# A change to a kernel

A Trainium2 kernel in raw Bass. Each change is traced through the code before it is run; then its result is given, and at the end why.

## The inputs

From the reference program:

~~~python
kernel_name = 'mk_adj_resnorm_d2_adj_r2_6ed1b0'
~~~

The reference program's inputs, by name, type and shape:

~~~text
x: float32 [8, 1024, 128]
adj: int32 [1024, 1024]
L0_gnn_W: float32 [128, 128]
L0_gnn_a: float32 [256, 1]
L1_gnn_wq: float32 [128, 128]
L1_gnn_bq: float32 [128]
L1_gnn_wk: float32 [128, 128]
L1_gnn_bk: float32 [128]
L1_gnn_wv: float32 [128, 128]
L1_gnn_bv: float32 [128]
L1_gnn_wo: float32 [128, 128]
L1_gnn_bo: float32 [128]
~~~

## The kernel

This version passes the check below. Parts that the changes do not touch are left out, as marked.

~~~python
import concourse.bass as bass
from concourse import mybir
from contextlib import ExitStack
F32 = mybir.dt.float32
BF16 = mybir.dt.bfloat16
F8 = mybir.dt.float8e4
F32R = mybir.dt.float32r
I32 = mybir.dt.int32
ACT = mybir.ActivationFunctionType
ALU = mybir.AluOpType
AX = mybir.AxisListType
B, N, F = 8, 1024, 128
H, D = 4, 32
P = 128
T = N // P
HALF = 512
NH = N // HALF
U = H * T
SQ = 32
EPS = 1e-5
SLOPE = 0.2
# ... lines 22 to 35 stand in the diff
class Chain:
    def __init__(self, engine, sem, start):
        self.engine, self.sem, self.at = engine, sem, start
    def __call__(self, instruction):
        instruction.then_inc(self.sem, 1)
# ... lines 41 to 44 left out
        self.before, self.total = {}, 0
# ... lines 46 to 49 left out
PREP0 = Steps("x_in*1 xT xT_out h h_out s2 s2_out")
NORM = " stats aggr eps pow norm store*1"
TILE0 = Steps("in*2 xT xT_out s1 s1_out z lrelu bias e max neg exp pT pT_out agg rec y" + NORM)
PREP1 = Steps("x_in*1 xT xT_out k k_out v v_out")
HEAD = Steps("s e max some neg exp pT pT_out agg least rec rec_some o")
TILE1 = Steps("in*2 xT xT_out q q_out bias " + " ".join(f"head{h}_{n}" for h in range(H) for n in HEAD.before)
              + " oT oT_out proj y bo" + NORM)
BATCH_STEPS = PREP0.total + T * TILE0.total + PREP1.total + T * TILE1.total
def build(nc, x, adj, W, a, wq, bq, wk, bk, wv, bv, wo, bo, ident_in, out):
    ctx = ExitStack()
    with ctx:
        def sb(name, shape, dt):
            return ctx.enter_context(nc.sbuf_tensor(name, shape, dt))
        def sem(name):
            return ctx.enter_context(nc.semaphore(name))
        ident = sb("ident", [P, P], F32)
        ident16 = sb("ident16", [P, P], BF16)
        ones16 = sb("ones16", [P, P], BF16)
        w_t = sb("w_t", [P, 5, P], F32)
        w_aug = sb("w_aug", [P, F + 2], F32)
        mean_of = sb("mean_of", [P, P], F32)
# ... lines 71 to 80 left out
        xnat = sb("xnat", [P, T, F], F32)
        xT = sb("xT", [P, N], F32)
        haug = sb("haug", [P, T, F + 1], F32)
        hsum = sb("hsum", [P, F], F32)
        hmean = sb("hmean", [P, F], F32)
        s12 = sb("s12", [P, T, 2], F32)
        e_s2 = sb("e_s2", [P, T], F32)
        e_s2s = sb("e_s2s", [P, T], F32)
        p0 = sb("p0", [P, T, N], F32)
        adj_in = p0[:, :, :].bitcast(I32)
        y0 = sb("y0", [P, T, F], F32)
        e_s1 = y0[:, :, :].rearrange("p t c -> p (t c)")
        rec0 = sb("rec0", [P, T], F32)
        x1 = sb("x1", [P, T, F], F32)
        x1T = xT
        x1_flat = x1[:, :, :].rearrange("p t c -> p (t c)")
        qk = sb("qk", [P, 4, N], F32R)
        q_st = sb("q_st", [P, H, N], F32R)
        k_st = sb("k_st", [P, H, N], F32R)
        v_nat = x1T[:, :].rearrange("p (t c) -> p t c", c=F)
# ... lines 101 to 114 left out
        y1 = sb("y1", [P, T, F], F32)
        y1_flat = y1[:, :, :].rearrange("p t c -> p (t c)")
        stats = sb("stats", [P, 2, T, 6], F32)
        lnw = sb("lnw", [P, 2, 6, T], F32)
# ... lines 119 to 125 left out
        col = sb("col", [P, 8], F32)
        ps_s = [ctx.enter_context(nc.psum_tensor(f"ps_s{i}", [P, N], F32)) for i in range(2)]
        ps_o = [ctx.enter_context(nc.psum_tensor(f"ps_o{i}", [P, HALF], F32)) for i in range(2)]
        ps_ac = ctx.enter_context(nc.psum_tensor("ps_ac", [P, HALF], F32))
        ps_b = ctx.enter_context(nc.psum_tensor("ps_b", [P, HALF], F32))
# ... lines 131 to 141 left out
        a_job = sem("a_job")
        a_evac = sem("a_evac")
        e_ready = sem("e_ready")
        hsum_ready = sem("hsum_ready")
        p0_raw = sem("p0_raw")
        p0_ready = sem("p0_ready")
        p0_by_dve = sem("p0_by_dve")
        y0_job = sem("y0_job")
        y0_evac = sem("y0_evac")
# ... lines 151 to 156 stand in the diff
        x1T_evac = sem("x1T_evac")
        qk_hi = sem("qk_hi")
        qk_lo = sem("qk_lo")
        v_evac = sem("v_evac")
        v_ready = sem("v_ready")
# ... lines 162 to 171 left out
        y1_evac = sem("y1_evac")
        out_ready = sem("out_ready")
# ... lines 174 to 177 left out
        s12_chain = sem("s12_chain")
# ... lines 179 to 182 left out
        out_v = out.rearrange("b (p t) f -> b p t f", t=T)
        g_adj, g_z, g_e = adj_in[:, 0, :], p0[:, 1, :], p0[:, 2, :]
        g_bias, g_p, g_pT = p0[:, 3, :], p0[:, 4, :], p0[:, 5, :]
        g_x, g_xT, g_qT, g_o = y1[:, 0, :], y1[:, 1, :], y1[:, 2, :], y1[:, 3, :]
        g_oT, g_y, g_wa2 = y1[:, 4, :], y1[:, 5, :], y1[:, 6, :]
        g_h, g_s2, g_kT, g_v = y0, x1_flat, num, v_nat
        block = ctx.enter_context(nc.Block())
        def mask_bank(nt):
            return ps_s[nt % 2][:, (nt // 2 % 2) * HALF:(nt // 2 % 2 + 1) * HALF].bitcast(BF16)
        def first_batch(b):
            return isinstance(b, int) and b == 0
        def last_batch(b):
# ... lines 195 to 202 stand in the diff
            return T * (b - 1) + tiles
        def unit(b, k):
            return b * U + k + 1
        def y1_count(b, j=0):
            return 1 + 2 * b + j
# ... lines 208 to 214 left out
        def _(sync):
            nc.sync.dma_start(ident[:, :], ident_in).then_inc(loaded, 16)
# ... lines 217 to 224 left out
            nc.sync.dma_start(xnat[:, :, :], x_v[0]).then_inc(x_loaded, 16)
# ... lines 226 to 228 left out
            def held(count):
                return count if isinstance(count, int) else sync.snap(count)
            def load_x(b):
                rows = x_v[held(b)]
                sync.wait_ge(x_lonely, held(T * b))
                nc.sync.dma_start(xnat[:, :, :], rows).then_inc(x_loaded, 16)
            def stack(b, h, wait_scores=True):
                rows = slice(h * D, (h + 1) * D)
                parts, used = held(2 * NH * (b + 1)), held(unit(b - 1, T * (h + 1) - 1))
                if h == 0:
                    sync.wait_ge(qk_lo, parts)
                if wait_scores:
                    sync.wait_ge(s_ready, used)
                for r in range(4):
                    at = slice(r * D, (r + 1) * D)
# ... lines 244 to 250 stand in the diff
                if more_b:
                    for h in range(H):
                        stack(b + 1, h)
                if more_x:
                    load_x(b + 3)
                store(b)
            def general_path():
                adj_t = adj.rearrange("(p t) m -> p t m", t=T)
                with sync.Fori(0, B) as b:
                    xb, ob = x_v[b], out_v[b]
                    sync.wait_ge(turn, 1 + b * BATCH_STEPS)
                    nc.sync.dma_start(xnat[:, :, :], xb).then_inc(turn, 16)
                    with sync.Fori(0, T) as t:
# ... lines 264 to 267 left out
                        nc.sync.dma_start(out_v[b, :, t, :], g_y).then_inc(turn, 16)
                    sync.wait_ge(turn, prep1(b))
                    nc.sync.dma_start(xnat[:, :, :], ob).then_inc(turn, 16)
                    with sync.Fori(0, T) as t:
                        sync.wait_ge(turn, tile1(b, t))
                        nc.sync.dma_start(g_adj, adj_t[:, t, :]).then_inc(turn, 16)
                        nc.sync.dma_start(g_x, out_v[b, :, t, :]).then_inc(turn, 16)
                        sync.wait_ge(turn, tile1(b, t) + TILE1.before["store"])
                        nc.sync.dma_start(out_v[b, :, t, :], g_y).then_inc(turn, 16)
                sync.wait_ge(turn, 1 + B * BATCH_STEPS)
# ... lines 278 to 286 left out
            sync.wait_ge(out_stored, 1 + 16 * B)
# ... lines 288 to 292 left out
        def _(pe):
            mm, tr = nc.tensor.matmul, nc.tensor.transpose
            def setup():
# ... lines 296 to 301 left out
                mm(ps_ac[:, 0:2], w_t[:, 0, :], a12[:, :], start=True, stop=True).then_inc(set_pe, 1)
            def setup_mask(nt):
                pe.wait_ge(set_dve, 2 + nt + 1)
                if nt >= 4:
                    pe.wait_ge(mask_ready, nt - 3)
                for mt in range(T):
                    last = tr(mask_bank(nt)[:, mt * P:(mt + 1) * P], adj01[:, nt, mt:N:T], ident16[:, :])
                last.then_inc(mask_job, 1)
            def setup_degrees():
                pe.wait_ge(mask_ready, T)
                for nt in range(T):
                    for mt in range(T):
                        last = mm(ps_s[1][:, nt:nt + 1], mask01[:, mt, nt * P:(nt + 1) * P],
                                  ones16[:, 0:1], start=mt == 0, stop=mt == T - 1)
                last.then_inc(degrees_job, 1)
            def setup_degree_rows():
                for c in range(NH):
                    for mt in range(T):
# ... lines 320 to 352 stand in the diff
                lo, hi = H_JOBS[j]
                if i < 2:
                    pe.wait_ge(p0_ready, masked_by_pool(b, T // 2 * (i + 1)))
                    if isinstance(b, int) and b < 2:
                        pe.wait_ge(p0_by_dve, T // 2 * b + T // 4 * (i + 1))
                if i == 0:
                    if bank_free is not None:
                        pe.wait_ge(v_evac, bank_free)
# ... lines 361 to 398 stand in the diff
                h, c, pair = k // T, k // GROUP % NH, k % GROUP
                if k % T == 0:
                    pe.wait_ge(stacked[h], 16 * 8 * (b + 1))
                if isinstance(b, int) and b == 0 and k < S_BUF:
# ... lines 403 to 406 left out
                for i in range(2):
                    t = 2 * pair + i
                    o = ps_s[k % S_BUF][:, i * HALF:(i + 1) * HALF]
                    mm(o, k_st[:, h, t * P:(t + 1) * P], q_st[:, h, c * HALF:(c + 1) * HALF], start=True, stop=False)
                    last = mm(o, masked_diag[:, :], mask_off[:, t, c * HALF:(c + 1) * HALF], start=False, stop=True)
                last.then_inc(s_ready, 1)
            def values(b, k):
# ... lines 414 to 416 left out
                if pair == 0 and not (isinstance(b, int) and b == 0 and g < 2):
                    pe.wait_ge(o_evac, G * b + g - 1)
                pe.wait_ge(p_ready, unit(b, k))
                for i in range(2):
                    for part in (p_hi, p_lo):
                        last = mm(ps_o[g % 2][:, :], vaug[:, h, 2 * pair + i, :],
                                  part[:, k % P_BUF, i * HALF:(i + 1) * HALF],
# ... lines 424 to 433 stand in the diff
                    t = 4 * j + i
                    last = mm(c_bank(b, j)[:, i * P:(i + 1) * P], oT[:, t * P:(t + 1) * P], w_t[:, 4, :],
                              start=True, stop=True)
                last.then_inc(c_job, 1)
            def body(b, now, stage_a, stage_b, after):
                first = isinstance(b, int) and b < 0
                for s in range(TURN, TURN + U):
                    k = s + 2
                    if now and k < U:
                        scores(b, k)
                    elif after and k >= U:
# ... lines 445 to 481 stand in the diff
            for c in range(NH):
                a_s1(0, c)
# ... lines 484 to 496 stand in the diff
            body(B - 2, True, False, True, True)
            body(B - 1, True, False, False, False)
            pe.wait_ge(end_chain, 4)
            mm(ps_b[0:1, 0:1], safe[:, 3:4], safe[:, 2:3], start=True, stop=True).then_inc(safe_sum, 1)
            def g_x_prep(steps, base):
                pe.wait_ge(turn, base + steps.before["xT"])
                for t in range(T):
                    last = tr(ps_s[0][:, t * P:(t + 1) * P], xnat[:, t, :], ident[:, :])
                last.then_inc(turn, 1)
            def g_tile_start(steps, base):
                pe.wait_ge(turn, base + steps.before["xT"])
                tr(ps_b[:, 0:P], g_x, ident[:, :]).then_inc(turn, 1)
            def g_rows(base, steps, name, rhs, width):
                pe.wait_ge(turn, base + steps.before[name + "pT"])
                for m in range(T):
                    last = tr(ps_s[1][:, m * P:(m + 1) * P], g_p[:, m * P:(m + 1) * P], ident[:, :])
                last.then_inc(turn, 1)
                pe.wait_ge(turn, base + steps.before[name + "agg"])
                for m in range(T):
                    last = mm(ps_b[:, 0:width], g_pT[:, m * P:(m + 1) * P], rhs(m), start=m == 0, stop=m == T - 1)
                last.then_inc(turn, 1)
            def general_path():
                with pe.Fori(0, B) as b:
# ... lines 520 to 532 left out
                    with pe.Fori(0, T) as t:
# ... lines 534 to 536 left out
                        mm(ps_b[:, 0:1], g_xT, w_aug[:, F:F + 1], start=True, stop=True).then_inc(turn, 1)
# ... lines 538 to 550 left out
                    with pe.Fori(0, T) as t:
# ... lines 552 to 554 left out
                        mm(ps_b[:, 0:P], w_t[:, 1, :], g_xT, start=True, stop=True).then_inc(turn, 1)
                        for h in range(H):
                            rows = slice(h * D, (h + 1) * D)
# ... lines 558 to 564 left out
                        tr(ps_b[:, 0:P], g_o, ident[:, :]).then_inc(turn, 1)
                        pe.wait_ge(turn, base + TILE1.before["proj"])
                        mm(ps_b[:, 0:P], g_oT, w_t[:, 4, :], start=True, stop=True).then_inc(turn, 1)
# ... lines 568 to 572 left out
        def _(act):
            def setup():
                act.wait_ge(set_pe, 1)
                nc.scalar.copy(w_t[:, 0:4, :], ps_b[:, :].rearrange("p (i o) -> p i o", o=P)).then_inc(set_act, 1)
                nc.scalar.copy(w_t[:, 4, :], ps_ac[:, 0:P]).then_inc(set_act, 1)
            def setup_mask(nt):
                act.wait_ge(mask_job, nt + 1)
                nc.scalar.activation(mask01[:, :, nt * P:(nt + 1) * P],
                                     mask_bank(nt).rearrange("p (m n) -> p m n", n=P),
                                     ACT.Identity, saturate=False).then_inc(mask_ready, 1)
            def a_xT(b, j):
# ... lines 584 to 597 stand in the diff
                act.wait_ge(a_evac, A_JOBS * b + 2 + len(H_JOBS))
                if not (isinstance(b, int) and b == 0):
                    act.wait_ge(p0_raw, T * b)
                nc.scalar.activation(e_s2[:, :], s12[:, :, 1], ACT.Exp)
                nc.scalar.activation(e_s2s[:, :], s12[:, :, 1], ACT.Exp, scale=SLOPE).then_inc(e_ready, 1)
            def a_s1(b, c):
# ... lines 604 to 629 stand in the diff
                if not (start and k < 2):
                    act.wait_ge(p_ready, unit(b, k - 2))
                nc.scalar.activation(pr[:, k % 2, :], ps_s[k % S_BUF][:, :], ACT.Exp, scale=float(D) ** -0.5)
                if not (start and k < P_BUF):
                    act.wait_ge(pv_done, unit(b, k - P_BUF))
                nc.scalar.activation(p_hi[:, k % P_BUF, :], ps_s[k % S_BUF][:, :], ACT.Exp,
                                     scale=float(D) ** -0.5).then_inc(p_hi_ready, 1)
            def group_out(b, g):
                h, c = g // NH, g % NH
                rows, cols = slice(h % 2 * 2 * D, (h % 2 + 1) * 2 * D), slice(c * HALF, (c + 1) * HALF)
                act.wait_ge(pv_done, unit(b, GROUP * (g + 1) - 1))
                if g % 4 == 0 and not (isinstance(b, int) and b == 0):
                    act.wait_ge(den_used, 2 * b - 1 + h // 2)
                nc.scalar.copy(low_den[rows, h // 2, cols], ps_o[g % 2][2 * D:4 * D, :]).then_inc(o_den, 1)
            def body(b, now, stage_a, stage_b, after):
                for s in range(TURN, TURN + U):
                    k = s + 1
                    if now and k < U:
                        exp_unit(b, k)
                    elif after and k >= U:
                        exp_unit(b + 1, k - U)
                    if s % GROUP == 1:
                        g = s // GROUP - 1
                        if now and g < G:
                            group_out(b, g)
                        elif after and g >= G:
                            group_out(b + 1, g - G)
                    if stage_a:
# ... lines 658 to 663 left out
                        if s == 14:
                            a_h(b + 2, 2)
                            a_exp(b + 2)
                        if s in (15, 16):
# ... lines 668 to 673 stand in the diff
                        if 19 <= s < 23:
                            b_qk(b + 1, s - 19)
                        if s in (25, 26, 27):
                            b_v(b + 1, s - 25)
# ... lines 678 to 682 left out
            for j in range(len(H_JOBS)):
# ... lines 684 to 686 left out
            for c in range(NH):
                a_s1(0, c)
                setup_mask(len(H_JOBS) + c)
            for nt in range(len(H_JOBS) + NH, T):
                setup_mask(nt)
            a_mean(0)
# ... lines 693 to 697 left out
            def g_step(steps, base, name, dst, src, **bias):
                act.wait_ge(turn, base + steps.before[name])
                if bias:
                    nc.scalar.activation(dst, src, ACT.Identity, **bias).then_inc(turn, 1)
                else:
                    nc.scalar.copy(dst, src).then_inc(turn, 1)
            def g_exp(steps, base, name, scale):
                act.wait_ge(turn, base + steps.before[name + "exp"])
                nc.scalar.activation(g_p, g_e, ACT.Exp, bias=col[:, 1:2], scale=scale,
                                     accum_out=col[:, 2:3]).then_inc(turn, 1)
# ... lines 708 to 734 left out
        def _(dve):
            v = nc.vector
            def setup():
# ... lines 738 to 741 left out
                v.memset(den_min[:, :], 1.0).then_inc(y1_evac, 1)
# ... lines 743 to 748 left out
                v.tensor_copy(ident16[:, :], ident[:, :]).then_inc(set_dve, 1)
                dve.wait_ge(set_pe, 2)
                v.tensor_copy(w_aug[:, F:F + 2], ps_ac[:, 0:2]).then_inc(set_dve, 1)
# ... lines 752 to 769 left out
            def mask_weights(b, t):
                dve.wait_ge(mask_ready, T)
                dve.wait_ge(p0_raw, T * b + t + 1)
                v.tensor_tensor(p0[:, t, :], p0[:, t, :], mask01[:, t, :], ALU.mult).then_inc(p0_by_dve, 1)
            def a_hsum(b):
                dve.wait_ge(a_evac, A_JOBS * b + 2 + len(H_JOBS))
                v.tensor_reduce(hsum[:, :], haug[:, :, 0:F].rearrange("p t c -> p c t"), AX.X,
                                ALU.add).then_inc(hsum_ready, 1)
            def a_guard(b):
                link = Chain(dve, s12_chain, 2 * b)
                link(v.tensor_tensor(s12_max[:, :, :], s12_max[:, :, :], s12[:, :, :], ALU.max))
                link(v.scalar_tensor_tensor(out=s12_max[:, :, :], in0=s12[:, :, :], scalar=-1.0,
                                            in1=s12_max[:, :, :], op0=ALU.mult, op1=ALU.max))
            def a_weights(b, t):
                if t == 0:
                    dve.wait_ge(a_evac, A_JOBS * (b + 1) - 1)
                    dve.wait_ge(e_ready, b + 1)
                v.tensor_scalar(p0[:, t, :], e_s1, e_s2[:, t:t + 1], e_s2s[:, t:t + 1],
                                ALU.mult, ALU.max).then_inc(p0_raw, 1)
            def a_lonely(b, t):
                if t == 0:
                    dve.wait_ge(a_evac, A_JOBS * (b + 1))
                    dve.wait_ge(p0_raw, T * (b + 1))
                v.scalar_tensor_tensor(out=y0[:, t, :], in0=hmean[:, :], scalar=lonely[:, t:t + 1],
# ... lines 794 to 800 stand in the diff
                link(v.reciprocal(rec0[:, lo:hi], rec0[:, lo:hi]))
                dve.wait_ge(x_lonely, T * b + hi)
                for i, t in enumerate(range(lo, hi)):
                    last = v.scalar_tensor_tensor(out=y0[:, t, :], in0=sums[:, i, 0:F], scalar=rec0[:, t:t + 1],
                                                  in1=y0[:, t, :], op0=ALU.mult, op1=ALU.add)
                last.then_inc(y0_evac, 1)
                dve.wait_ge(y0_evac, len(H_JOBS) * b + j + 1)
                for t in range(lo, hi):
                    last = v.bn_stats(stats[:, 0, t, :], y0[:, t, :])
                last.then_inc(stats_ready[0], 1)
            def ln_squares(b, layer):
                dve.wait_ge(stats_ready[layer], (len(H_JOBS), 2)[layer] * (b + 1))
                link = Chain(dve, ln_chain[layer], LN_LINKS * b)
                even, odd = stats[:, layer, :, 0:3], stats[:, layer, :, 3:6]
                w = lnw[:, layer]
                v.tensor_tensor(w[:, 0, :], even[:, :, 1], odd[:, :, 1], ALU.add)
                v.tensor_tensor(w[:, 2, :], even[:, :, 2], odd[:, :, 2], ALU.add)
                link(v.tensor_tensor(w[:, 1, :], even[:, :, 1], odd[:, :, 1], ALU.subtract))
                v.scalar_tensor_tensor(out=w[:, 3, :], in0=w[:, 1, :], scalar=0.25, in1=w[:, 1, :],
                                       op0=ALU.mult, op1=ALU.mult).then_inc(ln_chain[layer], 1)
            def ln_variance(b, layer):
# ... lines 822 to 859 stand in the diff
                v.tensor_tensor(p_lo[:, k % P_BUF, :], pr[:, k % 2, :], p_hi[:, k % P_BUF, :],
                                ALU.subtract).then_inc(p_ready, 1)
            def group_out(b, g):
                rows, cols = slice(g // NH * D, (g // NH + 1) * D), slice(g % NH * HALF, (g % NH + 1) * HALF)
                h = g // NH
                if g == 0 and not (isinstance(b, int) and b == 0):
                    dve.wait_ge(oT_ready, b)
                dve.wait_ge(o_den, G * b + g + 1)
                v.tensor_tensor(num[rows, cols], ps_o[g % 2][0:D, :], low_den[h % 2 * 2 * D:(h % 2 * 2 + 1) * D, h // 2, cols],
                                ALU.add).then_inc(o_evac, 1)
            def den_squares(b, i):
# ... lines 871 to 874 left out
                for h in range(2 * i, 2 * i + 2):
                    rows = slice((h % 2 * 2 + 1) * D, (h % 2 * 2 + 2) * D)
                    last = v.tensor_tensor(den_sq[h * D:(h + 1) * D, :], oT[rows, 0:N:SQ], lonely_sq[rows, :], ALU.add)
# ... lines 878 to 888 left out
            def batch_out(b):
                dve.wait_ge(o_evac, G * (b + 1))
                v.tensor_tensor(oT[:, :], num[:, :], oT[:, :], ALU.mult).then_inc(oT_ready, 1)
            def y1_rows(b, j):
# ... lines 893 to 897 left out
                v.tensor_tensor(y1[:, ts, :], c_bank(b, j)[:, :].rearrange("p (t c) -> p t c", c=F),
                                x1res[:, ts, :], ALU.add).then_inc(y1_evac, 1)
                dve.wait_ge(y1_evac, y1_count(b, j + 1))
# ... lines 901 to 903 left out
            def body(b, now, stage_a, stage_b, after):
                first = isinstance(b, int) and b < 0
                for s in range(TURN, TURN + U):
                    if now and s < U:
                        low_part(b, s)
                    elif after and s >= U:
                        low_part(b + 1, s - U)
                    if s % GROUP == 2:
                        g = s // GROUP - 1
                        if now and g < G:
                            group_out(b, g)
                        elif after and g >= G:
# ... lines 916 to 924 left out
                    if stage_b:
                        if s == 12:
                            ln_squares(b + 1, 0)
                        if s == 13:
# ... lines 929 to 951 stand in the diff
                            den_squares(b, 0)
                        if s == 35:
                            den_squares(b, 1)
                        if s == 36:
# ... lines 956 to 969 stand in the diff
            a_guard(0)
            for t in range(T):
                a_weights(0, t)
            for t in range(1, T, 2):
# ... lines 974 to 978 left out
            for j in range(len(H_JOBS)):
                y0_rows(0, j)
            body(-1, False, True, True, True)
            with dve.Fori(0, B - 2) as b:
                body(b, True, True, True, True)
            body(B - 2, True, False, True, True)
            body(B - 1, True, False, False, False)
# ... lines 986 to 995 left out
            v.tensor_scalar(general[0:1, 0:1], ps_b[0:1, 0:1], float(P), None, ALU.not_equal).then_inc(turn, 1)
# ... lines 997 to 1002 left out
            def g_norm(steps, base):
# ... lines 1004 to 1007 left out
                v.bn_aggr(col[:, 5:7], stats[:, 0, 0, :]).then_inc(turn, 1)
                g_step(steps, base, "eps")
                v.tensor_scalar(col[:, 7:8], col[:, 6:7], EPS, None, ALU.add).then_inc(turn, 1)
                g_step(steps, base, "norm")
                v.tensor_scalar(g_y, g_y, col[:, 5:6], col[:, 7:8], ALU.subtract, ALU.mult).then_inc(turn, 1)
            def g_max(steps, base, name, scale):
                g_step(steps, base, name + "max")
                v.tensor_reduce(col[:, 0:1], g_e, AX.X, ALU.max).then_inc(turn, 1)
                if name:
                    g_step(steps, base, name + "some")
                    v.tensor_scalar(col[:, 3:4], col[:, 0:1], 0.5 * MASKED, None, ALU.is_gt).then_inc(turn, 1)
                g_step(steps, base, name + "neg")
                if name:
                    v.scalar_tensor_tensor(out=col[:, 1:2], in0=col[:, 0:1], scalar=-scale, in1=col[:, 3:4],
                                           op0=ALU.mult, op1=ALU.mult).then_inc(turn, 1)
                else:
                    v.tensor_scalar(col[:, 1:2], col[:, 0:1], -scale, None, ALU.mult).then_inc(turn, 1)
            def g_layer0_tile(b, t):
                base = tile0(b, t)
                g_step(TILE0, base, "z")
                v.tensor_scalar(g_z, g_s2, col[:, 4:5], None, ALU.add).then_inc(turn, 1)
# ... lines 1029 to 1032 left out
                v.tensor_scalar(by_tile(g_bias), in_tiles(g_adj), 1.0, 1e9, ALU.subtract, ALU.mult).then_inc(turn, 1)
# ... lines 1034 to 1037 left out
                v.reciprocal(col[:, 2:3], col[:, 2:3]).then_inc(turn, 1)
                g_step(TILE0, base, "y")
                v.scalar_tensor_tensor(out=g_y, in0=ps_b[:, 0:F], scalar=col[:, 2:3], in1=g_x,
                                       op0=ALU.mult, op1=ALU.add).then_inc(turn, 1)
                g_norm(TILE0, base)
            def g_layer1_tile(b, t):
                base = tile1(b, t)
                g_step(TILE1, base, "bias")
                v.tensor_scalar(by_tile(g_bias), in_tiles(g_adj), 0.0, MASKED, ALU.is_equal, ALU.mult).then_inc(turn, 1)
                for h in range(H):
# ... lines 1048 to 1052 left out
                    v.tensor_scalar(col[:, 2:3], col[:, 2:3], 0.5, None, ALU.max).then_inc(turn, 1)
                    g_step(TILE1, base, name + "rec")
                    v.reciprocal(col[:, 2:3], col[:, 2:3]).then_inc(turn, 1)
                    g_step(TILE1, base, name + "rec_some")
                    v.tensor_tensor(col[:, 2:3], col[:, 2:3], col[:, 3:4], ALU.mult).then_inc(turn, 1)
                    g_step(TILE1, base, name + "o")
                    v.tensor_scalar(g_o[:, h * D:(h + 1) * D], ps_b[:, 0:D], col[:, 2:3], None,
                                    ALU.mult).then_inc(turn, 1)
                g_step(TILE1, base, "y")
                v.tensor_tensor(g_y, ps_b[:, 0:F], g_x, ALU.add).then_inc(turn, 1)
# ... lines 1063 to 1065 left out
            def general_path():
                dve.wait_ge(out_stored, 1 + 16 * B)
                v.tensor_scalar(g_wa2, ones16[:, :], w_aug[:, F + 1:F + 2], None, ALU.mult).then_inc(end_chain, 1)
                dve.wait_ge(end_chain, 5)
                with dve.Fori(0, B) as b:
# ... lines 1071 to 1073 left out
                    v.tensor_tensor(g_v[:, :, :], ps_s[0][:, :].rearrange("p (t c) -> p t c", c=F),
                                    bv_bc[:, :].unsqueeze(1).to_broadcast([P, T, F]), ALU.add).then_inc(turn, 1)
# ... lines 1076 to 1082 left out
        def _(pool):
            def weights(b, t):
                if isinstance(b, int) and b < 2:
# ... lines 1086 to 1088 left out
                pool.wait_ge(p0_raw, T * b + t + 1)
                nc.gpsimd.tensor_tensor(pool_wait[:, t:t + 1], half_neg[:, 0:1], half_neg[:, 0:1], ALU.mult)
                nc.gpsimd.tensor_tensor(p0[:, t, :], p0[:, t, :], mask01[:, t, :],
                                        ALU.mult).then_inc(p0_ready, 1)
            def rstd(b, layer):
# ... lines 1094 to 1099 stand in the diff
                    pool.wait_ge(y1_evac, y1_count(b))
                nc.gpsimd.tensor_tensor(x1res[:, :, :], x1[:, :, :],
                                        bo_bc[:, :].unsqueeze(1).to_broadcast([P, T, F]),
                                        ALU.add).then_inc(x1res_ready, 1)
            def v_low(b, h):
                pool.wait_ge(v_hi, H * b + h + 1)
                nc.gpsimd.tensor_tensor(vaug[:, h, :, 2 * D:3 * D], v_nat[:, :, h * D:(h + 1) * D],
                                        vaug[:, h, :, 0:D].bitcast(F32), ALU.subtract).then_inc(v_ready, 1)
            def body(b, now, stage_a, stage_b):
                if stage_b:
                    rstd(b + 1, 0)
                if stage_a:
                    for t in range(T):
                        weights(b + 2, t)
                if stage_b:
                    for h in range(H):
                        v_low(b + 1, h)
                if now:
# ... lines 1118 to 1127 left out
            def g_pow(steps, base):
                pool.wait_ge(turn, base + steps.before["pow"])
                nc.gpsimd.tensor_tensor(col[:, 7:8], col[:, 7:8], half_neg[:, 0:1], ALU.pow).then_inc(turn, 1)
# ... lines 1131 to 1155 left out
~~~

## The check

Each version is built for the chip and then run in the instruction-level simulator with its race detector on. The run must end, and the outputs must be finite and agree with the reference within bounds. A version can fail by a data race, a semaphore race, a deadlock, NaN or inf, wrong values, a read of memory that it has not written, or a refusal by the build. The simulator fills memory that was never written with NaN and refuses most reads of bytes that still belong to an earlier tile.

## Change 1, to the kernel above

~~~diff
--- before.py
+++ after.py
@@ -22,14 +22,16 @@
 MASKED = -1e30
 TURN = 12
 C_AT = 38
-B1_AT = [25 + i for i in range(13)] + [39, 41, 42]
+B1_AT = [25, 26, 27, 28, 29, 30, 32, 33, 34, 35, 36, 37, 39, 40, 41, 42]
+HSUM_AT = 16
 WEIGHTS_AT = {17: [0, 1], 18: [2], 19: [3], 20: [4], 21: [5], 23: [6], 24: [7]}
-LONELY_AT = {28: 0, 29: 2, 31: 4, 32: 6}
+LONELY_AT = {28: 0, 29: 2, 32: 4, 33: 6}
 S_BUF, P_BUF = 2, 4
 GROUP = 4
 G = U // GROUP
 H_JOBS = [(0, 3), (3, 6), (6, 8)]
-A_JOBS = 2 + len(H_JOBS) + NH + 1
+S1_JOB = 2 + len(H_JOBS)
+A_JOBS = S1_JOB + NH + 1
 LN_LINKS = 4
 S12_LIMIT = 32.0
 SUM_LIMIT = 2.0 ** -60
@@ -151,6 +153,7 @@
         stats_ready = [sem(f"stats_ready{i}") for i in range(2)]
         var_ready = [sem(f"var_ready{i}") for i in range(2)]
         rstd_ready = [sem(f"rstd_ready{i}") for i in range(2)]
+        shift_ready = sem("shift_ready")
         x1_ready = sem("x1_ready")
         x1res_ready = sem("x1res_ready")
         b_job = sem("b_job")
@@ -195,8 +198,12 @@
             return isinstance(b, int) and b == B - 1
         def c_bank(b, j):
             return ps_b if last_batch(b) and j == 1 else ps_ac
-        def b_bank(b, job):
-            return (ps_b, ps_o[0], ps_o[1])[job % 3] if first_batch(b) else ps_b
+        def a_bank(j):
+            return ps_ac if j % 2 == 0 or j == A_JOBS - 1 else ps_b
+        def b2_bank(j):
+            return (ps_b, ps_ac)[j % 2]
+        def y0_bank(b, j):
+            return (ps_b, ps_o[0], ps_o[1])[j] if first_batch(b) else ps_b
         def masked_by_pool(b, tiles):
             if isinstance(b, int) and b < 2:
                 return (b * T + tiles + 1) // 2
@@ -244,7 +251,7 @@
                     nc.sync.dma_start(q_st[at, h, :].bitcast(F32), qk[rows, r % 2, :].bitcast(F32)).then_inc(stacked[h], 16)
                     nc.sync.dma_start(k_st[at, h, :].bitcast(F32), qk[rows, 2 + r // 2, :].bitcast(F32)).then_inc(stacked[h], 16)
             def store(b):
-                rows, ready = out_v[held(b)], held(2 * (b + 1))
+                rows, ready = out_v[held(b)], held(b + 1)
                 sync.wait_ge(out_ready, ready)
                 nc.sync.dma_start(rows, y1[:, :, :]).then_inc(out_stored, 16)
             def body(b, more_x, more_b):
@@ -320,33 +327,42 @@
                         last = mm(ps_s[0][:, c * HALF:(c + 1) * HALF], ones16[:, :],
                                   mask01[:, mt, c * HALF:(c + 1) * HALF], start=mt == 0, stop=mt == T - 1)
                 last.then_inc(degrees_job, 1)
-            def a_start(b, j, c_before):
-                if j:
-                    pe.wait_ge(a_evac, A_JOBS * b + j)
-                elif c_before is not None:
-                    pe.wait_ge(y1_evac, y1_count(c_before))
-            def a_transpose(b, j, c_before):
-                a_start(b, j, c_before)
+            def a_start(b, j):
+                if j > 1:
+                    pe.wait_ge(a_evac, A_JOBS * b + j - 1)
+                elif j == 1 and not first_batch(b):
+                    pe.wait_ge(y0_evac, 1 if isinstance(b, int) and b == 1 else len(H_JOBS) * b)
+                elif j == 0 and not (isinstance(b, int) and b < 2):
+                    pe.wait_ge(y1_evac, y1_count(b - 2))
+            def a_transpose(b, j):
+                a_start(b, j)
                 if j == 0:
                     pe.wait_ge(x_loaded, 16 * (b + 1))
                 for i in range(4):
-                    last = tr(ps_ac[:, i * P:(i + 1) * P], xnat[:, 4 * j + i, :], ident[:, :])
+                    last = tr(a_bank(j)[:, i * P:(i + 1) * P], xnat[:, 4 * j + i, :], ident[:, :])
                 last.then_inc(a_job, 1)
             def a_h(b, j):
-                a_start(b, 2 + j, None)
+                a_start(b, 2 + j)
+                if j == 0:
+                    pe.wait_ge(a_evac, A_JOBS * b + 2)
                 for i, t in enumerate(range(*H_JOBS[j])):
-                    last = mm(ps_ac[:, i * (F + 2):(i + 1) * (F + 2)], xT[:, t * P:(t + 1) * P],
+                    last = mm(a_bank(2 + j)[:, i * (F + 2):(i + 1) * (F + 2)], xT[:, t * P:(t + 1) * P],
                               w_aug[:, :], start=True, stop=True)
                 last.then_inc(a_job, 1)
             def a_s1(b, c):
-                a_start(b, 2 + len(H_JOBS) + c, None)
+                a_start(b, S1_JOB + c)
+                pe.wait_ge(a_evac, A_JOBS * b + S1_JOB)
                 for i in range(4):
-                    last = tr(ps_ac[:, i * P:(i + 1) * P], s12[:, 4 * c + i, 0:1].to_broadcast([P, P]), ident[:, :])
+                    last = tr(a_bank(S1_JOB + c)[:, i * P:(i + 1) * P], s12[:, 4 * c + i, 0:1].to_broadcast([P, P]),
+                              ident[:, :])
                 last.then_inc(a_job, 1)
-            def a_mean(b):
-                a_start(b, A_JOBS - 1, None)
+            def a_mean(b, v_before):
+                a_start(b, A_JOBS - 1)
+                pe.wait_ge(a_evac, A_JOBS * (b + 1) - 1)
+                if v_before is not None:
+                    pe.wait_ge(v_evac, v_before)
                 pe.wait_ge(hsum_ready, b + 1)
-                mm(ps_ac[:, 0:F], mean_of[:, :], hsum[:, :], start=True, stop=True).then_inc(a_job, 1)
+                mm(a_bank(A_JOBS - 1)[:, 0:F], mean_of[:, :], hsum[:, :], start=True, stop=True).then_inc(a_job, 1)
             def b1_half(b, i, bank_free):
                 nt, half = i // 2, i % 2
                 j = [k for k, (lo, hi) in enumerate(H_JOBS) if lo <= nt < hi][0]
@@ -361,38 +377,30 @@
                 elif nt == lo and half == 0 and not first_batch(b):
                     pe.wait_ge(y0_evac, len(H_JOBS) * b + j)
                 for t in range(half * T // 2, (half + 1) * T // 2):
-                    last = mm(b_bank(b, j)[:, (nt - lo) * (F + 1):(nt - lo + 1) * (F + 1)], p0[:, t, nt * P:(nt + 1) * P],
+                    last = mm(y0_bank(b, j)[:, (nt - lo) * (F + 1):(nt - lo + 1) * (F + 1)], p0[:, t, nt * P:(nt + 1) * P],
                               haug[:, t, :], start=t == 0, stop=t == T - 1)
                 if nt == hi - 1 and half == 1:
                     last.then_inc(y0_job, 1)
-            def b_x1T(b, j, y0_free):
+            def b_x1T(b, j, a_before, y0_before):
                 pe.wait_ge(x1_ready, 2 * b + j + 1)
                 if j == 0:
-                    pe.wait_ge(y0_evac, y0_free)
-                elif not first_batch(b):
-                    pe.wait_ge(x1T_evac, 2 * b + j)
+                    pe.wait_ge(a_evac, a_before)
+                    pe.wait_ge(y0_evac, y0_before)
                 for i in range(4):
-                    last = tr(b_bank(b, j)[:, i * P:(i + 1) * P], x1[:, 4 * j + i, :], ident[:, :])
+                    last = tr(b2_bank(j)[:, i * P:(i + 1) * P], x1[:, 4 * j + i, :], ident[:, :])
                 last.then_inc(b_job, 1)
             def b_qk(b, j):
                 if j == 0:
                     pe.wait_ge(x1T_evac, 2 * (b + 1))
-                elif not first_batch(b):
-                    pe.wait_ge(qk_lo, 4 * b + j)
-                elif j == 3:
-                    pe.wait_ge(qk_lo, 1)
-                mm(b_bank(b, 2 + j)[:, :], w_t[:, 1 + j // NH, :], x1T[:, (j % NH) * HALF:(j % NH + 1) * HALF],
+                elif j > 1:
+                    pe.wait_ge(qk_lo, 4 * b + j - 1)
+                mm(b2_bank(2 + j)[:, :], w_t[:, 1 + j // NH, :], x1T[:, (j % NH) * HALF:(j % NH + 1) * HALF],
                    start=True, stop=True).then_inc(b_job, 1)
             def b_v(b, j):
-                if first_batch(b):
-                    pe.wait_ge(qk_lo, 2 + j)
-                elif j == 0:
-                    pe.wait_ge(qk_lo, 4 * (b + 1))
-                else:
-                    pe.wait_ge(v_evac, 2 * b + j)
+                pe.wait_ge(qk_lo, 4 * b + 3 + j)
                 for i in range(4):
                     t = 4 * j + i
-                    last = mm(b_bank(b, 6 + j)[:, i * P:(i + 1) * P], x1T[:, t * P:(t + 1) * P], w_t[:, 3, :],
+                    last = mm(b2_bank(6 + j)[:, i * P:(i + 1) * P], x1T[:, t * P:(t + 1) * P], w_t[:, 3, :],
                               start=True, stop=True)
                 last.then_inc(b_job, 1)
             def scores(b, k):
@@ -424,10 +432,11 @@
                                   start=pair == 0 and i == 0 and part is p_hi,
                                   stop=pair == GROUP - 1 and i == 1 and part is p_lo)
                 last.then_inc(pv_done, 1)
-            def c_project(b, j, a_before):
+            def c_project(b, j, a_before, v_before):
                 if j == 0:
                     pe.wait_ge(oT_ready, b + 1)
                     pe.wait_ge(a_evac, a_before)
+                    pe.wait_ge(v_evac, v_before)
                 elif not last_batch(b):
                     pe.wait_ge(y1_evac, y1_count(b, j))
                 for i in range(4):
@@ -445,37 +454,39 @@
                         scores(b + 1, k - U)
                     if stage_a:
                         if s == 12 and not first:
-                            a_transpose(b + 2, 0, b)
+                            a_transpose(b + 2, 0)
                         if s in (13, 14):
                             a_h(b + 2, 2 * (s - 13))
                         if s in (15, 16):
                             a_s1(b + 2, s - 15)
                         if s == 26:
-                            a_mean(b + 2)
+                            a_mean(b + 2, 2 * (b + 2))
                         if s in B1_AT:
                             b1_half(b + 2, B1_AT.index(s), 2 * (b + 2))
                     if stage_b:
                         if s in (17, 18):
-                            b_x1T(b + 1, s - 17, len(H_JOBS) * (b + 2))
+                            b_x1T(b + 1, s - 17, A_JOBS * (b + 3) - 1 if stage_a else A_JOBS * B,
+                                  len(H_JOBS) * (b + 2))
                         if 19 <= s < 23:
                             b_qk(b + 1, s - 19)
                         if s in (23, 24):
                             b_v(b + 1, s - 23)
                     if now and s in (C_AT, C_AT + 2):
-                        c_project(b, (s - C_AT) // 2, A_JOBS * (b + 3) if stage_a else A_JOBS * B)
+                        c_project(b, (s - C_AT) // 2, A_JOBS * (b + 3) if stage_a else A_JOBS * B,
+                                  2 * (b + 2) if stage_b else 2 * B)
                     if now and s <= U:
                         values(b, s - 1)
                     elif after and s > U:
                         values(b + 1, s - 1 - U)
                     if stage_a:
                         if s == 12 and not first:
-                            a_transpose(b + 2, 1, b)
+                            a_transpose(b + 2, 1)
                         if s == 13:
                             a_h(b + 2, 1)
             setup()
             pe.wait_ge(set_dve, 2)
             for j in range(2):
-                a_transpose(0, j, None)
+                a_transpose(0, j)
             for j in range(len(H_JOBS)):
                 a_h(0, j)
                 setup_mask(j)
@@ -484,13 +495,13 @@
                 setup_mask(len(H_JOBS) + c)
             for nt in range(len(H_JOBS) + NH, T):
                 setup_mask(nt)
-            a_mean(0)
+            a_mean(0, None)
             setup_degrees()
             setup_degree_rows()
             for i in range(2 * T):
                 b1_half(0, i, None)
                 if i in (11, 13):
-                    a_transpose(1, (i - 11) // 2, None)
+                    a_transpose(1, (i - 11) // 2)
             body(-1, False, True, True, True)
             with pe.Fori(0, B - 2) as b:
                 body(b, True, True, True, True)
@@ -584,14 +595,14 @@
                 act.wait_ge(a_job, A_JOBS * b + j + 1)
                 if j == 0 and not (isinstance(b, int) and b < 2):
                     act.wait_ge(v_ready, H * (b - 1))
-                nc.scalar.copy(xT[:, j * HALF:(j + 1) * HALF], ps_ac[:, :]).then_inc(a_evac, 1)
+                nc.scalar.copy(xT[:, j * HALF:(j + 1) * HALF], a_bank(j)[:, :]).then_inc(a_evac, 1)
             def a_h(b, j):
                 lo, hi = H_JOBS[j]
                 act.wait_ge(a_job, A_JOBS * b + 2 + j + 1)
                 if j == 0 and not (isinstance(b, int) and b == 0):
                     act.wait_ge(hsum_ready, b)
                     act.wait_ge(s12_chain, 2 * b)
-                src = ps_ac[:, 0:(hi - lo) * (F + 2)].rearrange("p (t c) -> p t c", c=F + 2)
+                src = a_bank(2 + j)[:, 0:(hi - lo) * (F + 2)].rearrange("p (t c) -> p t c", c=F + 2)
                 nc.scalar.copy(haug[:, lo:hi, 0:F], src[:, :, 0:F])
                 nc.scalar.copy(s12[:, lo:hi, :], src[:, :, F:F + 2]).then_inc(a_evac, 1)
             def a_exp(b):
@@ -604,26 +615,32 @@
                 act.wait_ge(a_job, A_JOBS * b + 2 + len(H_JOBS) + c + 1)
                 if not first_batch(b):
                     act.wait_ge(x1_ready, 2 * (b - 1) + c + 1)
-                nc.scalar.activation(e_s1[:, c * HALF:(c + 1) * HALF], ps_ac[:, :], ACT.Exp,
+                nc.scalar.activation(e_s1[:, c * HALF:(c + 1) * HALF], a_bank(S1_JOB + c)[:, :], ACT.Exp,
                                      scale=1.0 - SLOPE).then_inc(a_evac, 1)
             def a_mean(b):
                 act.wait_ge(a_job, A_JOBS * (b + 1))
                 nc.scalar.copy(hmean[:, :], ps_ac[:, 0:F]).then_inc(a_evac, 1)
             def b_x1T(b, j):
                 act.wait_ge(b_job, 8 * b + j + 1)
-                nc.scalar.copy(x1T[:, j * HALF:(j + 1) * HALF], b_bank(b, j)[:, :]).then_inc(x1T_evac, 1)
+                nc.scalar.copy(x1T[:, j * HALF:(j + 1) * HALF], b2_bank(j)[:, :]).then_inc(x1T_evac, 1)
             def b_qk(b, j):
                 act.wait_ge(b_job, 8 * b + 2 + j + 1)
                 if j == 0 and not (isinstance(b, int) and b == 0):
                     for h in range(H):
                         act.wait_ge(stacked[h], 16 * 8 * b)
-                nc.scalar.activation(qk[:, 2 * (j // NH), (j % NH) * HALF:(j % NH + 1) * HALF], b_bank(b, 2 + j)[:, :],
+                nc.scalar.activation(qk[:, 2 * (j // NH), (j % NH) * HALF:(j % NH + 1) * HALF], b2_bank(2 + j)[:, :],
                                      ACT.Identity, bias=(bq_col, bk_col)[j // NH][:, :]).then_inc(qk_hi, 1)
             def b_v(b, h):
                 act.wait_ge(v_evac, 2 * (b + 1))
                 if not (isinstance(b, int) and b == 0):
                     act.wait_ge(pv_done, unit(b - 1, T * (h + 1) - 1))
                 nc.scalar.copy(vaug[:, h, :, 0:D], v_nat[:, :, h * D:(h + 1) * D]).then_inc(v_hi, 1)
+            def out_rows(b):
+                act.wait_ge(shift_ready, b + 1)
+                for t in range(T):
+                    last = nc.scalar.activation(y1[:, t, :], y1[:, t, :], ACT.Identity,
+                                                bias=lnw[:, 1, 1, t:t + 1], scale=lnw[:, 1, 5, t:t + 1])
+                last.then_inc(out_ready, 1)
             def exp_unit(b, k):
                 start = isinstance(b, int) and b == 0
                 act.wait_ge(s_ready, unit(b, k))
@@ -668,6 +685,8 @@
                             a_s1(b + 2, s - 15)
                         if s == 26:
                             a_mean(b + 2)
+                    if now and s == TURN + U - 1:
+                        out_rows(b)
                     if stage_b:
                         if s in (17, 18):
                             b_x1T(b + 1, s - 17)
@@ -794,7 +813,7 @@
                                        in1=xnat[:, t, :], op0=ALU.mult, op1=ALU.add).then_inc(x_lonely, 1)
             def y0_rows(b, j):
                 lo, hi = H_JOBS[j]
-                sums = b_bank(b, j)[:, 0:(hi - lo) * (F + 1)].rearrange("p (t c) -> p t c", c=F + 1)
+                sums = y0_bank(b, j)[:, 0:(hi - lo) * (F + 1)].rearrange("p (t c) -> p t c", c=F + 1)
                 dve.wait_ge(y0_job, len(H_JOBS) * b + j + 1)
                 link = Chain(dve, rec_chain, 2 * (len(H_JOBS) * b + j))
                 link(v.tensor_tensor(rec0[:, lo:hi], sums[:, :, F], lonely[:, lo:hi], ALU.add))
@@ -822,38 +841,36 @@
                 link = Chain(dve, ln_chain[layer], LN_LINKS * b + 2)
                 w = lnw[:, layer]
                 dve.wait_ge(ln_chain[layer], LN_LINKS * b + 2)
-                v.tensor_scalar(w[:, 0, :], w[:, 0, :], 0.5, None, ALU.mult)
+                v.tensor_scalar(w[:, 0, :], w[:, 0, :], (0.5, -0.5)[layer], None, ALU.mult)
                 link(v.tensor_scalar(w[:, 3, :], w[:, 3, :], EPS, None, ALU.add))
                 v.scalar_tensor_tensor(out=w[:, 4, :], in0=w[:, 2, :], scalar=1.0 / F, in1=w[:, 3, :],
                                        op0=ALU.mult, op1=ALU.add).then_inc(var_ready[layer], 1)
                 dve.wait_ge(var_ready[layer], b + 1)
                 link(v.scalar_tensor_tensor(out=poison[:, :], in0=w[:, 4, :], scalar=0.0, in1=poison[:, :],
                                             op0=ALU.mult, op1=ALU.add))
-            def ln_apply(b, layer, j, src, dst):
-                dve.wait_ge(rstd_ready[layer], b + 1)
-                w = lnw[:, layer]
-                for t in range(4 * j, 4 * j + 4):
-                    last = v.tensor_scalar(dst[:, t, :], src[:, t, :], w[:, 0, t:t + 1], w[:, 5, t:t + 1],
-                                           ALU.subtract, ALU.mult)
-                return last
             def x1_rows(b, j):
                 if j == 0 and not (isinstance(b, int) and b == 0):
                     dve.wait_ge(x1res_ready, b)
-                ln_apply(b, 0, j, y0, x1).then_inc(x1_ready, 1)
+                dve.wait_ge(rstd_ready[0], b + 1)
+                w = lnw[:, 0]
+                for t in range(4 * j, 4 * j + 4):
+                    last = v.tensor_scalar(x1[:, t, :], y0[:, t, :], w[:, 0, t:t + 1], w[:, 5, t:t + 1],
+                                           ALU.subtract, ALU.mult)
+                last.then_inc(x1_ready, 1)
             def qk_low(b, j):
                 col = slice((j % NH) * HALF, (j % NH + 1) * HALF)
                 dve.wait_ge(qk_hi, 4 * b + j + 1)
                 if j == 0 and not (isinstance(b, int) and b == 0):
                     for h in range(H):
                         dve.wait_ge(stacked[h], 16 * 8 * b)
-                v.scalar_tensor_tensor(out=qk[:, 2 * (j // NH) + 1, col], in0=b_bank(b, 2 + j)[:, :],
+                v.scalar_tensor_tensor(out=qk[:, 2 * (j // NH) + 1, col], in0=b2_bank(2 + j)[:, :],
                                        scalar=(bq_col, bk_col)[j // NH][:, :], in1=qk[:, 2 * (j // NH), col],
                                        op0=ALU.add, op1=ALU.subtract).then_inc(qk_lo, 1)
             def v_rows(b, j):
                 dve.wait_ge(b_job, 8 * b + 6 + j + 1)
                 if j == 0 and not (isinstance(b, int) and b == 0):
                     dve.wait_ge(v_ready, H * b)
-                v.tensor_tensor(v_nat[:, 4 * j:4 * j + 4, :], b_bank(b, 6 + j)[:, :].rearrange("p (t c) -> p t c", c=F),
+                v.tensor_tensor(v_nat[:, 4 * j:4 * j + 4, :], b2_bank(6 + j)[:, :].rearrange("p (t c) -> p t c", c=F),
                                 bv_bc[:, :].unsqueeze(1).to_broadcast([P, 4, F]), ALU.add).then_inc(v_evac, 1)
             def low_part(b, k):
                 dve.wait_ge(p_hi_ready, unit(b, k))
@@ -929,23 +946,22 @@
                             ln_variance(b + 1, 0)
                         if s in (14, 15):
                             x1_rows(b + 1, s - 14)
-                        if 19 <= s < 23:
-                            qk_low(b + 1, s - 19)
-                        if s in (23, 24):
-                            v_rows(b + 1, s - 23)
+                        if 20 <= s < 24:
+                            qk_low(b + 1, s - 20)
+                        if s in (24, 25):
+                            v_rows(b + 1, s - 24)
                     if stage_a:
                         if s in WEIGHTS_AT and not first:
                             for t in WEIGHTS_AT[s]:
                                 a_weights(b + 2, t)
-                        if s == 24:
+                        if s == HSUM_AT:
+                            a_hsum(b + 2)
                             a_guard(b + 2)
-                        if s == 25:
-                            a_hsum(b + 2)
                         if s in LONELY_AT:
                             for t in range(LONELY_AT[s], LONELY_AT[s] + 2):
                                 a_lonely(b + 2, t)
                         for j, (_, hi) in enumerate(H_JOBS):
-                            if s == B1_AT[2 * hi - 1]:
+                            if s == B1_AT[2 * hi - 1] + 1:
                                 y0_rows(b + 2, j)
                     if now:
                         if s == 27:
@@ -956,14 +972,12 @@
                             den_reciprocals(b)
                         if s == 37:
                             batch_out(b)
-                        if s in (C_AT, C_AT + 2):
+                        if s in (C_AT + 1, C_AT + 3):
                             y1_rows(b, (s - C_AT) // 2)
-                        if s == C_AT + 2:
+                        if s == C_AT + 3:
                             ln_squares(b, 1)
-                        if s == C_AT + 3:
+                        if s == C_AT + 4:
                             ln_variance(b, 1)
-                        if s in (C_AT + 4, C_AT + 5):
-                            ln_apply(b, 1, s - C_AT - 4, y1, y1).then_inc(out_ready, 1)
             setup()
             setup_adj()
             a_hsum(0)
@@ -1094,6 +1108,10 @@
                 pool.wait_ge(var_ready[layer], b + 1)
                 nc.gpsimd.tensor_tensor(lnw[:, layer, 5, :], lnw[:, layer, 4, :], half_neg[:, :],
                                         ALU.pow).then_inc(rstd_ready[layer], 1)
+                if layer == 1:
+                    pool.wait_ge(rstd_ready[1], b + 1)
+                    nc.gpsimd.tensor_tensor(lnw[:, 1, 1, :], lnw[:, 1, 0, :], lnw[:, 1, 5, :],
+                                            ALU.mult).then_inc(shift_ready, 1)
             def residual(b):
                 pool.wait_ge(x1_ready, 2 * (b + 1))
                 if not (isinstance(b, int) and b == 0):
~~~

### Trace

1. The diff in order.
   - Constants: `B1_AT`, `HSUM_AT=16`, `LONELY_AT`, `S1_JOB=5`; `A_JOBS` = 5+2+1 = 8, as before.
   - New semaphore `shift_ready`.
   - `b_bank` is split into `b2_bank` (ps_b/ps_ac) and `y0_bank`; `a_bank` (ps_ac/ps_b) is new and replaces stage A's fixed ps_ac.
   - `store` waits `out_ready` for b+1 rather than 2(b+1).
   - PE: `a_start`, `a_h`, `a_s1`, `a_mean`, `b_x1T`, `b_qk`, `b_v`, `c_project` get new banks and waits.
   - ACT: reads through the new bank names; `out_rows` is new, on y1, at s=43.
   - DVE: `ln_apply` is removed, layer 1's w0 is negated, the schedule moves.
   - Pool: a product into `lnw[:,1,1,:]`, then `shift_ready`.

2. Bank map. Jobs a0..a7 sit in ac, b, ac, b, ac, b, ac, ac (`j == A_JOBS - 1` forces the last). Jobs b0..b7 sit in b, ac, b, ac, b, ac, b, ac. y0 sits in ps_b, and for batch 0 in ps_b, ps_o[0], ps_o[1].

3. Inside stage A for batch n, is each bank drained before its next write? a2 (ac) needs a0: `j > 1` waits 8n+1, and `a_h` adds 8n+2. a3 (b) needs a1: 8n+2. a4 (ac) needs a2: 8n+3. a5 (b) needs a3, value 8n+4; `a_s1` waits 8n+5. a6 (ac) needs a4, value 8n+5: met. a7 (ac) needs a6, value 8n+7: `A_JOBS * (b + 1) - 1` = 8n+7. The inputs are covered too: xT by 8n+2, all of s12 by 8n+5.

4. Entry to stage A. a0 for n=b+2 waits `y1_count(b - 2)`, which is 1+2b: both y1 halves of batch b-1, the last ac user in the previous body. For n=2 this is 1, already met, and the last ac user is a7 of batch 1. Is that closed? `x_loaded` 48 follows `load_x(2)`, which waits `x_lonely` 16, and `a_lonely(1,0)` waits `a_evac` 16. Yes. For n=1 in the prologue the same path gives `a_evac` 8.

5. a1 (ps_b). n=1 is issued at i=13 of batch 0's y0 halves. Job 0 (i 0..5) used ps_b and `y0_evac` 1 is awaited; jobs 1 and 2 are in ps_o. For n=b+2 the wait is 3(b+2), all y0 of batch b+1, the last ps_b user. n=0: ps_b was read by ACT's setup copy into w_t, which PE's a12 product consumes before `set_dve` 2. The wait between them is in lines left out, but `a_transpose(0, j)` follows the wait on `set_dve` 2, which depends on that product of w_t.

6. Stage B on batch b+1. b0 and b1 wait `a_evac` 8(b+3)-1, so a5 and a6 of batch b+2 are drained, and `y0_evac` 3(b+2). In body(B-2), stage A is absent: who orders b1 in ps_ac behind DVE's `y1_rows(B-3, 1)`? That read is at s=41 of the previous body, followed by DVE's own `dve.wait_ge(y1_evac, y1_count(b, j + 1))`. The `y0_evac` 3B increment comes at s=43, later on the same queue, and PE waits for it. Closed.

7. b2 (b) and b3 (ac) follow `x1T_evac` 2(n+1). b4 (b) waits `qk_lo` 4n+1: DVE's read of b2, itself after `qk_hi`, so ACT has finished too. b5 waits 4n+2 for b3. b6 waits 4n+3 for b4, b7 waits 4n+4 for b5. DVE's `v_rows` overwrites x1T through v_nat: half 0 waits `b_job` 8n+7, after PE's last read of columns 0..511, and b7 reads only 512..1023.

8. After stage B. y0 half 0 waits `v_evac` 2(b+2), which frees ps_b. `a_mean` waits the same value, freeing ac from b7. `c_project` waits `a_evac` 8(b+3) or 64 and `v_evac` 2(b+2) or 16, so ac is free. The last batch puts c1 in ps_b, last used by b6 of batch 7, drained at 16. Values of batch 0 first use ps_o in body(-1) after s=32, behind the `y0_evac` 3 awaited at s=17.

9. Schedule. `B1_AT` has 6+6+4 = 16 entries. y0 jobs end on PE at s=30, 37, 42, and DVE reads at 31, 38, 43, inside range(12,44). PE waits for job 0's drain at s=32 and job 1's at 39. Lonely rows 0..3 are written by 29 and 4..7 by 33, before `x_lonely` 8n+3, 8n+6, 8n+8 are awaited. c0 on PE is 38, DVE 39, c1 on PE 40, DVE 41.

10. Cycles? PE at 25 waits DVE at 25 (`v_rows` 1), whose `low_part(25)` needs ACT at 24, which needs scores from PE at 23. PE at 26 needs `hsum_ready` from DVE at 16, which needs ACT at 14. ACT at 43 needs Pool, which needs DVE at 42, which needs `low_part(b+1,10)` and ACT at 41. PE at 12 needs DVE at 43, which needs ACT at 42. All point backwards.

11. Moving `a_guard` to 16: it reads s12 after `a_hsum`'s wait for 8n+5, and ACT rewrites s12 only after `s12_chain` 2n. Nothing open.

12. Layer 1 arithmetic. w0 = -0.5·(even mean + odd mean) = -mean; Pool writes w1 = w0·rstd; ACT computes y·rstd + w1 = (y-mean)·rstd. Sign correct. The Trainium skill's ScalarE page allows per-partition pointer bias and scale. All Pool operands are SBUF [P,T].

13. Does Pool overwrite w1 while DVE still reads it? DVE's read of w1 increments `ln_chain`, `ln_variance` waits LN_LINKS·b+2, and only later comes `var_ready[1]`, which Pool awaits. The w0 write is ahead of the linked EPS add and its chain count. Pool also waits `rstd_ready[1]` before reading w5.

14. Does the next batch's `ln_squares` overwrite w1, or Pool w5, while ACT's `out_rows` still reads? DVE must first run `y1_rows(b+1)`, which overwrites y1 and so needs the store, which needs `out_ready` b+1 from ACT's last activation. The wait on that store is in lines 893-897, left out. The store's new value b+1 matches one increment per batch. Whether another left-out line waits `out_ready` at the old count cannot be seen.

15. y1 itself: `out_rows` follows `shift_ready`, hence DVE's `bn_stats` and y1 writes; each t is in place, disjoint, and the increment sits on the last ACT instruction of a FIFO queue. It runs for every batch, including B-1, since `now` is True at s=43.

16. Weighing. No printed line leaves a bank, count or value open. The riskiest access is b1 writing ps_ac in body(B-2) without stage A; DVE's `y1_evac` wait ahead of the awaited `y0_evac` 3B closes it. The reuse of lnw row 1 rests partly on an unseen store wait that y1 already requires. The forecast is a pass.

Verdict before the run: it passes the check (chance of passing: 86 in 100).

### Result

The version passed the check.

## Why change 1 passed

A near version failed with a data race:

~~~text
RaceCondition: Single-core race (core 0)
READ(s12) without proper synchronization with prior op WRITE(s12) which is Activation instruction #27, but this READ is only synchronized with Activation instructions through #23.
Prior Instruction I-2446 : ACT TensorCopy out=[dt.float32@s12_set:[[16, 128], [1, 6]]] in=[dt.float32@ps_ac_set+128:[[512, 128], [130, 3], [1, 2]]]  update:S[a_evac]++1
Current Instruction I-3524 : DVE TensorTensor out=[dt.float32@s12_max_set:[[16, 128], [1, 16]]] in=[dt.float32@s12_max_set:[[16, 128], [1, 16]], dt.float32@s12_set:[[16, 128], [1, 16]]] op=AluOpType.max  update:S[s12_chain]++1
Prior Instruction Traceback:
  File 
~~~

From that version to this one:

~~~diff
--- before.py
+++ after.py
@@ -956,6 +956,6 @@
                                 a_weights(b + 2, t)
                         if s == HSUM_AT:
+                            a_hsum(b + 2)
                             a_guard(b + 2)
-                            a_hsum(b + 2)
                         if s in LONELY_AT:
                             for t in range(LONELY_AT[s], LONELY_AT[s] + 2):
~~~

The easiest place to break is the move of `a_guard` from s=24 to `HSUM_AT = 16`. `a_guard` reads all of `s12` but contains no wait on `a_evac`. In the kernel before the change, for batches from 2 on, `a_weights(b + 2, 0)` at s=17 had already waited for `a_evac` 8n+7 on the same queue; in body(-1) `not first` turns that call off. At s=16 that wait comes too late. The passing version calls `a_hsum(b + 2)` first, and its `dve.wait_ge(a_evac, A_JOBS * b + 2 + len(H_JOBS))` requires 8n+5 for batch n, the increment on the third and last `s12` copy.

The near version has the two calls the other way round. Its message names exactly this pair: I-2446, the ACT copy of six `s12` values from `ps_ac` (tiles 0 to 2, since `a_bank(3)` is `ps_b`), and I-3524, the DVE max over 16 values of `s12`. The read was ordered only through Activation instruction #23, while the write is #27.

The deciding rule comes from the code and the message: a read on DVE of what ACT wrote needs an earlier wait on DVE that covers that write (here `a_evac` 8n+5). The Trainium skill's overview likewise says that engines synchronize only through semaphores.

The trace in hindsight. The forecast was right. Step 11 decided it: `a_guard` reads `s12` "after `a_hsum`'s wait for 8n+5", recounted as two transposes plus three h jobs. Step 16 ranked the `ps_ac` reuse in body(B-2) as riskiest; the near version shows that the order of two calls at s=16 was at least as fragile. Step 5 leaned on left-out setup lines and step 14 on the left-out store wait in `y1_rows`. The pass settles both for the simulator on the paths that ran, including that no unseen line there still waits for the old `out_ready` count. It settles nothing about the chip.

To carry over. When a call without its own wait is moved earlier on a queue, find which neighbour's wait had covered its reads, and check that a wait for the last producer still precedes it in the new order.
